# A change to a kernel

A Trainium2 kernel in raw Bass. Each change is traced through the code before it is run; then its result is given, and at the end why.

## The inputs

The reference program's inputs, by name, type and shape:

~~~text
x: float32 [32, 56, 256]
ctx_2048: float32 [32, 1500, 256]
mask_BxS2_bf1: bool [32, 1500]
mask_Bx1xSxS2_ff0: float32 [32, 1, 56, 1500]
L0_xattn_ln1_w: float32 [256]
L0_xattn_ln1_b: float32 [256]
L0_xattn_q_w: float32 [256, 256]
L0_xattn_q_b: float32 [256]
L0_xattn_k_w: float32 [256, 256]
L0_xattn_k_b: float32 [256]
L0_xattn_v_w: float32 [256, 256]
L0_xattn_v_b: float32 [256]
L0_xattn_cproj_w: float32 [256, 256]
L0_xattn_cproj_b: float32 [256]
L0_xattn_ln2_w: float32 [256]
L0_xattn_ln2_b: float32 [256]
L0_xattn_fc_w: float32 [256, 1024]
L0_xattn_fc_b: float32 [1024]
L0_xattn_proj_w: float32 [1024, 256]
L0_xattn_proj_b: float32 [256]
L1_xattn_Wq: float32 [256, 256]
L1_xattn_bq: float32 [256]
L1_xattn_Wk: float32 [256, 64]
L1_xattn_bk: float32 [64]
L1_xattn_Wv: float32 [256, 64]
L1_xattn_bv: float32 [64]
L1_xattn_Wo: float32 [256, 256]
L1_xattn_bo: float32 [256]
L1_xattn_gamma: float32 [256]
L1_xattn_beta: float32 [256]
~~~

## The kernel

This version passes the check below. Parts that the changes do not touch are left out, as marked.

~~~python
from contextlib import ExitStack
import numpy as np
import concourse.bass as bass
from concourse import mybir
F32 = mybir.dt.float32
BF16 = mybir.dt.bfloat16
U8 = mybir.dt.uint8
ALU = mybir.AluOpType
ACT = mybir.ActivationFunctionType
AX = mybir.AxisListType
B, LQ, D, LK = 32, 56, 256, 1500
TOK = B * LQ
# ... lines 13 to 18 left out
COLS = HU * LQ
SLOTS = NKT
# ... lines 21 to 24 left out
NMX = 3
STACK_DMAS = 9
SUB = 2 * LQ
CHUNK = 4 * SUB
NCHUNK = TOK // CHUNK
class Layer:
    def __init__(self, n, heads, kv_heads, eps):
        self.n, self.heads, self.kv, self.eps = n, heads, kv_heads, eps
        self.hd = D // heads
        self.ub = heads // HU
        self.upi = 2 * self.ub
        self.nu = B * self.ub
        self.hk = HU * kv_heads // heads
        self.m_row = 97 if n == 0 else 104
        self.kvd = kv_heads * self.hd
        self.second = 64 if n == 0 else LQ
        self.krows = min(128, self.kvd)
        self.scale = float(self.hd) ** -0.5
        if n == 0:
            self.events = {0: "V", 1: "V", 2: "V", 3: "m", 4: "V", 5: "V", 6: "K", 7: "V", 8: "K", 10: "K"}
        else:
            self.events = {3: "m", 5: "T", 8: "K"}
        self.npr = 3 if n == 0 else 4
        self.vt = NKT // self.ub
        self.v_copies = NKT if n == 0 else NCH
L0 = Layer(0, 16, 16, 1e-5)
L1 = Layer(1, 32, 8, 1e-6)
def wait(eng, sem, n, apart=False):
    if not isinstance(n, int):
        eng.wait_ge(sem, n)
        if apart:
            eng.nop(nofuse=True)
    elif n > 0:
        eng.wait_ge(sem, n)
def attention(nc, ly, q_stack, ctx_t, kmask, amask, wk, bk, wv, k_const, q_const, i2_d, ident_d, key_dram, o_t):
    P = f"a{ly.n}_"
    UB, UPI, NU, HD, HK, NPR = ly.ub, ly.upi, ly.nu, ly.hd, ly.hk, ly.npr
    NI = B // 2
    M = ly.m_row
    CR = 6 * HD
    VW = HD + 1
    OG = 2 if ly.n == 0 else 4
    VROW = ly.kv * VW
    first = ly.n == 0
    with ExitStack() as ctx:
        def sb(name, shape, dt):
            return ctx.enter_context(nc.sbuf_tensor(P + name, shape, dt))
        def pb(name, shape, dt=F32):
            return ctx.enter_context(nc.psum_tensor(P + name, shape, dt))
        def sem(name):
            return ctx.enter_context(nc.semaphore(P + name))
        stack_k = [sb(f"stack_k{i}", [128, HK, LKP], BF16) for i in range(4)]
        stack_q = [sb(f"stack_q{i}", [128, HU, LQ], BF16) for i in range(4)]
        ctxt = [sb(f"ctxt{i}", [128, KT, LK], F32) for i in range(2)]
        k32 = [sb(f"k32_{i}", [128, 4 * KP if first else LK], F32) for i in range(2)]
        k_rest = sb("k_rest", [128, 4 * KP if first else LK], F32)
        k_parts = [sb(f"k_parts{i}", [128, 3, LK], BF16) for i in range(2)]
        v_sb = [sb(f"v_sb{i}", [128, NKT, ly.kv, VW], F32) for i in range(2)]
        probs = [sb(f"probs{i}", [128, COLS], F32) for i in range(NPR)]
        ot_sb = [sb(f"ot_sb{i}", [128, OG, LQ], F32) for i in range(2)]
        w_sb = sb("w_sb", [128, KT, 2, ly.kvd], F32)
        bk_sb = sb("bk_sb", [128, 2], F32)
        ident = sb("ident", [128, 128], F32)
        identb = sb("identb", [128, 128], BF16)
        pair_max = [sb(f"pair_max{i}", [128, 4, NCH], F32) for i in range(2)]
        row_max = sb("row_max", [128, 4], F32)
        max_rest = sb("max_rest", [128, 4], F32)
        neg_parts = [sb(f"neg_parts{i}", [128, 4, 3], BF16) for i in range(2)]
        neg_rows = [sb(f"neg_rows{i}", [3, HU, LQ], BF16) for i in range(2)]
        if not first:
            v_t = [sb(f"v_t{i}", [128, LKP], F32) for i in range(2)]
        if first:
            kmask_sb = [sb(f"kmask{i}", [128, LK], U8) for i in range(2)]
            bias_row = [sb(f"bias_row{i}", [1, LK], BF16) for i in range(2)]
        else:
            mask_f = sb("mask_f", [128, LK], F32)
            mask_rest = sb("mask_rest", [128, LK], F32)
            mask_p = [sb(f"mask_p{i}", [128, LK], BF16) for i in range(2)]
            mask_p2 = [sb(f"mask_p2_{i}", [128, LK], BF16) for i in range(2)]
            mask_01 = [sb(f"mask_01_{i}", [128, LK], F32) for i in range(2)]
            stack_m = [sb(f"stack_m{i}", [128, LKP], BF16) for i in range(2)]
# ... lines 106 to 113 stand in the diff
        s_ctx = [sem(f"ctx_loaded{i}") for i in range(2)]
        s_kstore = [sem(f"key_parts_stored{i}") for i in range(2)]
        s_stack = [sem(f"stack_loaded{i}") for i in range(4)]
        s_neg = [sem(f"neg_rows_loaded{i}") for i in range(2)]
        s_ot = [sem(f"o_t_stored{i}") for i in range(2)]
        s_scored = sem("exp_tile_scored")
        s_exp = sem("exp_done")
        s_pv = sem("probs_used")
        s_otc = sem("o_t_copied")
        s_mxs = sem("max_tile_scored")
        s_mxd = sem("max_tile_reduced")
        s_rm = sem("row_max_steps")
        s_np = sem("neg_parts_done")
        s_pjf = sem("proj_bank_filled")
        s_vd = sem("value_tile_done")
        s_kd = sem("key_chunk_done")
        s_kp = sem("key_part_steps")
        s_vt = sem("value_chunk_copied")
        s_ng = sem("neg_rows_done")
        if first:
            s_bias = sem("bias_row_done")
        else:
            s_mf = sem("mask_loaded")
            s_ms = sem("mask_steps")
            s_m01 = sem("mask_01_done")
            s_m2 = sem("mask_p2_done")
            s_stm = sem("stack_m_loaded")
        def is_in(i, v, total=NU, per=UPI):
            return not isinstance(i, int) or 0 <= per * i + v < total
        def q(i, v, k):
            return (UPI // k) * i + v // k
        def keys_in(tile):
            return min(KP, LK - tile * KP)
        def chunk_len(n):
            return min(4 * KP, LK - 4 * KP * n)
        def chunk(n):
            return slice(4 * KP * n, 4 * KP * n + chunk_len(n))
        def pj_events(i, v, slot):
            found = []
            for e in ly.events.get(slot, ""):
                batch = v // UB
                if e == "m" and is_in(i, v + 1):
                    found.append(("m", 0))
                if e == "V" and is_in(i, batch + 1, B, 2):
                    n = [s for s in sorted(ly.events) if "V" in ly.events[s]].index(slot)
                    found.append(("V", (v % UB) * ly.vt + n))
                if e == "T" and v % UB < NCH and is_in(i, batch + 1, B, 2):
                    found.append(("T", v % UB))
                if e == "K" and is_in(i, batch + 2, B, 2):
                    if first:
                        found.append(("K", [s for s in sorted(ly.events) if "K" in ly.events[s]].index(slot)))
                    elif v % UB < NCH:
                        found.append(("K", v % UB))
            return found
        def all_events(i):
            return [(v, *e) for v in range(UPI) for s in range(SLOTS) for e in pj_events(i, v, s)]
# ... lines 170 to 175 stand in the diff
            with eng.Fori(1, NI - 2) as i:
                body(i)
            body(NI - 2)
            body(NI - 1)
        def stack_count(i, v):
            return 16 * STACK_DMAS * (q(i, v, 4) + 1)
        loads = [(w_sb[:, :, 0, :], wk.rearrange("(k p) n -> p k n", p=128)),
                 (w_sb[:, :, 1, :], wv.rearrange("(k p) n -> p k n", p=128)),
                 (bk_sb[0:ly.krows, 0:ly.kvd // ly.krows], bk[:]),
                 (ident[:], ident_d[:])]
        for s in range(4):
            loads.append((stack_k[s][128 - k_const.shape[0]:, :, 0:LK],
                          k_const.unsqueeze(1).to_broadcast([k_const.shape[0], HK, LK])))
# ... lines 189 to 195 stand in the diff
            eng.wait_ge(s_init, MEMSETS)
# ... lines 197 to 211 stand in the diff
                    if is_in(i, v + 3):
                        w = v + 3
                        s = w % 4
                        wb = w // UB
                        wait(sp, s_scored, SLOTS * (UPI * i + w - 3), apart=True)
                        if first:
                            wait(sp, s_kstore[w % 2], 16 * (q(i, w, 2) + 1), apart=True)
                            wait(sp, s_bias, 2 * i + wb + 1, apart=True)
                            sp.dma_start(stack_k[s][96:97, :, 0:LK],
                                         bias_row[wb % 2][:].unsqueeze(1).to_broadcast([1, HK, LK])
                                         ).then_inc(s_stack[s], 16)
                            src_k = key_dram[w % 4]
                        else:
                            wait(sp, s_kstore[wb % 2], 16 * (i + wb // 2 + 1), apart=True)
                            wait(sp, s_m2, 2 * i + wb + 1, apart=True)
                            sp.dma_start(stack_k[s][CR:CR + LQ, :, 0:LK],
                                         mask_p2[wb % 2][0:LQ, :].unsqueeze(1).to_broadcast([LQ, HK, LK])
                                         ).then_inc(s_stack[s], 16)
                            src_k = key_dram[wb % 2, (w % UB) * HK * HD:(w % UB + 1) * HK * HD]
                        src_k = src_k.rearrange("(d h) p n -> d p h n", d=HD)
                        col = (2 * i + wb) * LQ
                        for r in range(6):
                            sp.dma_start(stack_k[s][r * HD:(r + 1) * HD, :, 0:LK],
                                         src_k[:, K_PART[r]]).then_inc(s_stack[s], 16)
                        sp.dma_start(stack_q[s][0:CR, :, :],
                                     q_stack[w % UB, :, :, bass.ds(col, LQ)]).then_inc(s_stack[s], 16)
                        sp.dma_start(stack_q[s][M:M + 3, :, :],
                                     q_const[q_const.shape[0] - 3:, :].rearrange("p (h q) -> p h q", h=HU)).then_inc(s_stack[s], 16)
                    if is_in(i, v + 1):
                        w = v + 1
                        wait(sp, s_ng, UPI * i + w + 1, apart=True)
                        sp.dma_start(stack_q[w % 4][M:M + 3, :, :], neg_rows[w % 2][:]).then_inc(s_neg[w % 2], 16)
                    if not first and v % UB == 0 and is_in(i, b + 2, B, 2):
                        n = 2 * i + b + 2
                        wait(sp, s_m01, n, apart=True)
                        for h in range(2):
                            sp.dma_start(mask_f[h * LQ:(h + 1) * LQ, :], amask[n]).then_inc(s_mf, 16)
                    if not first and v % UB == 0 and is_in(i, b + 1, B, 2):
                        n = 2 * i + b + 1
                        wait(sp, s_m2, n + 1, apart=True)
                        wait(sp, s_scored, SLOTS * UB * (n - 1), apart=True)
                        for h in range(2):
                            sp.dma_start(stack_m[(b + 1) % 2][h * LQ:(h + 1) * LQ, 0:LK],
                                         mask_p[h][h * LQ:(h + 1) * LQ, :]).then_inc(s_stm, 16)
                    if v % UB == UB - 1 and is_in(i, b + 3, B, 2):
                        n = 2 * i + b + 3
                        if first:
                            wait(sp, s_vd, NKT * (n - 1), apart=True)
                        else:
                            wait(sp, s_kd, NCH * (n - 1), apart=True)
                            wait(sp, s_vt, NCH * (n - 1), apart=True)
                        load_ctx(n, (b + 1) % 2)
                    if first and is_in(i, v + 4):
                        w = v + 4
                        wait(sp, s_kp, KSTEPS * (UPI * i + w + 1), apart=True)
                        wait(sp, s_stack[w % 4], stack_count(i, w - 4), apart=True)
                        sp.dma_start(key_dram[w % 4], k_parts[w % 2][:]).then_inc(s_kstore[w % 2], 16)
            iterations(sp, body)
            for p in range(2):
                sp.wait_ge(s_ot[p], 16 * (NU // 2))
        @block.gpsimd
        def _(pool):
            for x in range(2):
                nc.gpsimd.memset(v_sb[x][:], 1.0).then_inc(s_init, 1)
            for x in range(4):
                nc.gpsimd.memset(stack_k[x][:, :, LK:LKP], 0.0).then_inc(s_init, 1)
            if not first:
                for t in (mask_f, mask_01[0], mask_01[1]):
                    nc.gpsimd.memset(t[:], 0.0).then_inc(s_init, 1)
                for x in range(2):
                    nc.gpsimd.memset(stack_m[x][:], 0.0).then_inc(s_init, 1)
                    nc.gpsimd.memset(v_t[x][:, LK:LKP], 0.0).then_inc(s_init, 1)
            ready(pool)
            def split_keys(i, w, x, n, slot, free):
                rows = ly.krows
                wait(pool, s_kd, NCH * (n + 1), apart=True)
                wait(pool, s_kstore[x], free, apart=True)
                src, rest, parts = k32[x][0:rows, :], k_rest[0:rows, :], k_parts[x][0:rows]
                nc.gpsimd.tensor_copy(parts[:, 0, :], src).then_inc(s_kp, 1)
                wait(pool, s_kp, 4 * n + 1, apart=True)
                nc.gpsimd.tensor_tensor(rest, src, parts[:, 0, :], ALU.subtract).then_inc(s_kp, 1)
                wait(pool, s_kp, 4 * n + 2, apart=True)
                nc.gpsimd.tensor_copy(parts[:, 1, :], rest).then_inc(s_kp, 1)
                wait(pool, s_kp, 4 * n + 3, apart=True)
                nc.gpsimd.tensor_tensor(parts[:, 2, :], rest, parts[:, 1, :], ALU.subtract).then_inc(s_kp, 1)
                wait(pool, s_kp, 4 * n + 4, apart=True)
                wait(pool, *slot, apart=True)
                return parts
            def body(i):
                for v in range(UPI):
                    b = v // UB
                    if not is_in(i, b + 2, B, 2):
                        continue
                    n = 2 * i + b + 2
                    if first:
                        if v % UB == 0:
                            wait(pool, s_ctx[b % 2], 32 * (i + b // 2 + 2), apart=True)
                            wait(pool, s_stack[(v + 1) % 4], stack_count(i, v + 1), apart=True)
                            nc.gpsimd.tensor_scalar(bias_row[b % 2][:], kmask_sb[b % 2][0:1, :], -1.0, BIG,
                                                    ALU.add, ALU.mult).then_inc(s_bias, 1)
                    elif v % UB == 0:
                        wait(pool, s_mf, 32 * (n + 1), apart=True)
                        wait(pool, s_stm, 32 * n, apart=True)
                        wait(pool, s_ms, 4 * n, apart=True)
                        nc.gpsimd.tensor_scalar(mask_f[:], mask_f[:], -BIG, None, ALU.max).then_inc(s_ms, 1)
                        wait(pool, s_ms, 4 * n + 1, apart=True)
                        nc.gpsimd.tensor_copy(mask_p[0][:], mask_f[:]).then_inc(s_ms, 1)
                        wait(pool, s_ms, 4 * n + 2, apart=True)
                        nc.gpsimd.tensor_tensor(mask_rest[:], mask_f[:], mask_p[0][:], ALU.subtract).then_inc(s_ms, 1)
                        wait(pool, s_ms, 4 * n + 3, apart=True)
                        nc.gpsimd.tensor_copy(mask_p[1][:], mask_rest[:]).then_inc(s_ms, 1)
                    elif v % UB == 1:
                        wait(pool, s_ms, 4 * n + 4, apart=True)
                        wait(pool, s_stack[(v + 2) % 4], stack_count(i, v + 2), apart=True)
                        nc.gpsimd.tensor_tensor(mask_p2[b % 2][:], mask_rest[:], mask_p[1][:],
                                                ALU.subtract).then_inc(s_m2, 1)
                    elif v % UB == 2:
                        parts = split_keys(i, v, b % 2, n, (s_stack[(v + 1) % 4], stack_count(i, v + 1)),
                                           16 * (i + b // 2 + 1))
                        pool.dma_start(key_dram[b % 2], parts).then_inc(s_kstore[b % 2], 16)
                    else:
                        wait(pool, s_m2, n + 1, apart=True)
                        wait(pool, s_mxd, SLOTS * UB * (n - 1), apart=True)
                        nc.gpsimd.tensor_tensor(mask_01[b % 2][:], mask_f[:], mask_p2[b % 2][:],
                                                ALU.subtract).then_inc(s_m01, 1)
            iterations(pool, body)
        @block.scalar
        def _(act):
            def drain_o(i, v):
                p = v % 2
                b = v // UB
                act.wait_ge(s_pv, SLOTS * (UPI * i + v + 1))
                wait(act, s_ot[p], 16 * q(i, v, 2))
                nc.scalar.copy(ot_sb[p][:], pv[p][:, 0:OG * LQ].rearrange("p (g q) -> p g q", g=OG)).then_inc(s_otc, 1)
                act.wait_ge(s_otc, UPI * i + v + 1)
# ... lines 347 to 353 stand in the diff
                                   pj[0:keys_in(n), 0:ly.kvd].rearrange("p (h d) -> p h d", d=HD)).then_inc(s_vd, 1)
                elif kind == "T":
                    nc.scalar.copy(v_sb[(b + 1) % 2][0:KP, 4 * n:4 * n + 4, :, 0:HD],
                                   pj[0:KP, 0:4 * ly.kvd].rearrange("p (t h d) -> p t h d", h=ly.kv, d=HD)).then_inc(s_vd, 1)
                else:
                    nc.scalar.copy(v_t[b % 2][64:128, chunk(n)], pj[64:128, 0:chunk_len(n)]).then_inc(s_vt, 1)
            def body(i):
                k = 0
                for v in range(UPI):
                    for slot in range(SLOTS):
                        if is_in(i, v):
                            t = SLOTS * (UPI * i + v) + slot
                            act.wait_ge(s_scored, t + 1)
                            wait(act, s_pv, t + 1 - NPR)
                            n = SLOTS * v + slot
                            nc.scalar.activation(probs[n % NPR][0:KP, :], ex[n % 2][0:KP, 0:COLS],
                                                 ACT.Exp).then_inc(s_exp, 1)
                        if slot == 2 and is_in(i, v) and is_in(i, v - 1):
                            drain_o(i, v - 1)
                        for kind, n in pj_events(i, v, slot):
                            if kind in "VT" or kind == "K" and not first:
                                bank_event(i, v, kind, n, k)
                            k += 1
            iterations(act, body)
# ... lines 378 to 391 stand in the diff
                        w, part = v + 4, k_parts[v % 2][:, :, chunk(n)]
                        key, rest = k32[0][:, 0:chunk_len(n)], k_rest[:, 0:chunk_len(n)]
                        done = KSTEPS * (UPI * i + w) + 4 * n
                        if n == 0:
                            wait(dve, s_kstore[w % 2], 16 * q(i, w, 2))
                        nc.vector.scalar_tensor_tensor(
                            out=key, in0=pj[:, 0:chunk_len(n)], scalar=bk_sb[:, w % UB:w % UB + 1],
                            in1=kmask_sb[b % 2][:, chunk(n)], op0=ALU.add, op1=ALU.mult).then_inc(s_kd, 1)
                        dve.wait_ge(s_kd, NCH * (UPI * i + w) + n + 1)
                        nc.vector.tensor_copy(part[:, 0], key).then_inc(s_kp, 1)
                        dve.wait_ge(s_kp, done + 1)
                        nc.vector.tensor_tensor(rest, key, part[:, 0], ALU.subtract).then_inc(s_kp, 1)
                        dve.wait_ge(s_kp, done + 2)
                        nc.vector.tensor_copy(part[:, 1], rest).then_inc(s_kp, 1)
                        dve.wait_ge(s_kp, done + 3)
                        nc.vector.tensor_tensor(part[:, 2], rest, part[:, 1], ALU.subtract).then_inc(s_kp, 1)
                    else:
                        if n == 0:
                            wait(dve, s_kp, 4 * (2 * i + b + 1))
                        r = ly.krows
                        nc.vector.tensor_scalar(k32[b % 2][0:r, chunk(n)], pj[0:r, 0:chunk_len(n)], bk_sb[0:r, 0:1],
                                                None, ALU.add).then_inc(s_kd, 1)
                else:
                    wait(dve, s_neg[(v + 1) % 2], 16 * q(i, v + 1, 2))
                    nc.vector.tensor_copy(
                        neg_rows[(v + 1) % 2][:].rearrange("p (a h) q -> p a h q", h=2),
                        pj[0:3, :].rearrange("p (a c) -> p a c", a=4)[:, :, 0:2 * ly.second].rearrange(
                            "p a (h q) -> p a h q", h=2)[:, :, :, 0:LQ]).then_inc(s_ng, 1)
            def body(i):
                k = 0
                for v in range(UPI):
                    for slot in range(SLOTS):
                        if is_in(i, v + 2):
                            w = v + 2
                            t = SLOTS * (UPI * i + w) + slot
                            pair, c = slot // NCH, slot % NCH
                            bank = mx[(SLOTS * w + slot) % NMX]
                            dst = pair_max[w % 2][:, pair, c:c + 1]
                            wait(dve, s_mxs, t + 1, apart=not first)
                            if first:
                                nc.vector.tensor_reduce(dst, bank[:, 0:CH], AX.X, ALU.max).then_inc(s_mxd, 1)
                            else:
                                wb = w // UB
                                if slot == 0 and w % UB == 0:
                                    wait(dve, s_m01, 2 * i + wb + 1, apart=True)
                                nc.vector.tensor_tensor_reduce(
                                    out=bank[:, 0:CH], in0=bank[:, 0:CH], in1=mask_01[wb % 2][:, c * CH:(c + 1) * CH],
                                    scale=1.0, scalar=-3.4028235e38, op0=ALU.add, op1=ALU.max,
                                    accum_out=dst).then_inc(s_mxd, 1)
                        for kind, n in pj_events(i, v, slot):
                            if kind in "mK":
                                bank_event(i, v, kind, n, k)
                            k += 1
                    if is_in(i, v + 2):
                        w = v + 2
                        g = 4 * (UPI * i + w)
                        parts = neg_parts[w % 2]
                        dve.wait_ge(s_mxd, SLOTS * (UPI * i + w + 1))
                        nc.vector.tensor_reduce(row_max[:], pair_max[w % 2][:], AX.X, ALU.max).then_inc(s_rm, 1)
                        dve.wait_ge(s_rm, g + 1)
                        wait(dve, s_ng, UPI * i + w - 1)
                        nc.vector.tensor_scalar(parts[:, :, 0], row_max[:], -1.0, None, ALU.mult).then_inc(s_rm, 1)
                        dve.wait_ge(s_rm, g + 2)
                        nc.vector.scalar_tensor_tensor(out=max_rest[:], in0=row_max[:], scalar=-1.0, in1=parts[:, :, 0],
                                                       op0=ALU.mult, op1=ALU.subtract).then_inc(s_rm, 1)
                        dve.wait_ge(s_rm, g + 3)
                        nc.vector.tensor_copy(parts[:, :, 1], max_rest[:]).then_inc(s_rm, 1)
                        dve.wait_ge(s_rm, g + 4)
                        nc.vector.tensor_tensor(parts[:, :, 2], max_rest[:], parts[:, :, 1],
                                                ALU.subtract).then_inc(s_np, 1)
            iterations(dve, body)
        @block.tensor
        def _(pe):
            ready(pe)
            pe.wait_ge(s_identb, 1)
            def exp_scores(i, v, slot):
                s, b = v % 4, v // UB
                k = SLOTS * v + slot
                bank = ex[k % 2]
                keys = slice(slot * KP, (slot + 1) * KP)
                if slot == 0:
                    pe.wait_ge(s_neg[v % 2], 16 * (q(i, v, 2) + 1))
                    if not first and v % UB == 0:
                        pe.wait_ge(s_stm, 32 * (2 * i + b + 1))
                wait(pe, s_exp, SLOTS * (UPI * i + v) + slot - 1)
                if first:
                    for h in range(HU):
                        mm = nc.tensor.matmul(bank[0:KP, h * LQ:(h + 1) * LQ], stack_k[s][:, h, keys],
                                              stack_q[s][:, h, :], start=True, stop=True, skip_group_check=True)
                else:
                    nc.tensor.matmul(bank[0:KP, 0:COLS], stack_m[b % 2][:, keys], i2[:], start=True, stop=False,
                                     skip_group_check=True)
                    for g in range(HK):
                        n = HU // HK
                        mm = nc.tensor.matmul(bank[0:KP, g * n * LQ:(g + 1) * n * LQ], stack_k[s][:, g, keys],
                                              stack_q[s][:, g * n:(g + 1) * n, :], start=False, stop=True,
                                              skip_group_check=True)
                mm.then_inc(s_scored, 1)
            def max_scores(i, w, slot):
                s = w % 4
                pair, c = slot // NCH, slot % NCH
                if slot == 0:
                    pe.wait_ge(s_stack[s], stack_count(i, w))
                wait(pe, s_mxd, SLOTS * (UPI * i + w) + slot + 1 - NMX)
                bank = mx[(SLOTS * w + slot) % NMX]
                keys = slice(c * CH, (c + 1) * CH)
                if first:
                    for h in range(2):
                        head = 2 * pair + h
                        mm = nc.tensor.matmul(bank[64 * h:64 * h + LQ, 0:CH], stack_q[s][:, head, :],
                                              stack_k[s][:, head, keys], start=True, stop=True,
                                              skip_group_check=True)
                else:
                    mm = nc.tensor.matmul(bank[0:2 * LQ, 0:CH], stack_q[s][:, 2 * pair:2 * pair + 2, :],
                                          stack_k[s][:, pair // 2, keys], start=True, stop=True)
                mm.then_inc(s_mxs, 1)
            def use_probs(i, v, slot):
                b = v // UB
                k = SLOTS * v + slot
                p = probs[k % NPR]
                bank = pv[v % 2]
                pe.wait_ge(s_exp, SLOTS * (UPI * i + v) + slot + 1)
                if slot == 0:
                    wait(pe, s_otc, UPI * i + v - 1)
                    if v % UB == 0:
                        pe.wait_ge(s_vd, ly.v_copies * (2 * i + b + 1))
                rows = keys_in(slot)
                if first:
                    for g in range(2):
                        for j in range(4):
                            head = 4 * g + j
                            mm = nc.tensor.matmul(bank[32 * j:32 * j + VW, g * LQ:(g + 1) * LQ],
                                                  v_sb[b % 2][0:rows, slot, (v % UB) * HU + head, :],
                                                  p[0:rows, head * LQ:(head + 1) * LQ],
                                                  start=(slot == 0 and g == 0), stop=(slot == SLOTS - 1),
                                                  skip_group_check=True)
                else:
                    for g in range(2):
                        j = 2 * (slot % 2) + g
                        mm = nc.tensor.matmul(bank[32 * j:32 * j + VW, 0:4 * LQ],
                                              v_sb[b % 2][0:rows, slot, 2 * (v % UB) + g, :],
                                              p[0:rows, g * 4 * LQ:(g + 1) * 4 * LQ],
# ... lines 534 to 545 stand in the diff
                    pe.wait_ge(s_vd, ly.v_copies * (2 * i + b + 1) + n + 1)
                elif kind == "K":
                    if not first:
                        pe.wait_ge(s_vt, NCH * (2 * i + b + 2) + n + 1)
                    pe.wait_ge(s_kd, NCH * (UPI * i + v + 4 if first else 2 * i + b + 2) + n + 1)
# ... lines 551 to 557 stand in the diff
                        mm = nc.tensor.matmul(pj[0:keys_in(n), 0:ly.kvd],
                                              ctxt[(b + 1) % 2][:, kt, n * KP:n * KP + keys_in(n)],
                                              w_sb[:, kt, 1, :], start=(kt == 0), stop=(kt == KT - 1))
                    mm.then_inc(s_pjf, 1)
                elif kind == "K":
                    if n == 0 and (not first or v % UB == 0):
                        pe.wait_ge(s_ctx[b % 2], (32 if first else 16) * (i + b // 2 + 2))
                    m = (v % UB) * 128 if first else 0
                    for kt in range(KT):
                        mm = nc.tensor.matmul(pj[:, 0:chunk_len(n)],
                                              w_sb[:, kt].rearrange("p a n -> p (a n)")[:, m:m + 128],
                                              ctxt[b % 2][:, kt, chunk(n)],
                                              start=(kt == 0), stop=(kt == KT - 1))
                    mm.then_inc(s_pjf, 1)
                elif kind == "T":
                    wait(pe, s_vt, NCH * (2 * i + b + 1) + n + 1, apart=True)
                    for t in range(4):
                        at = (4 * n + t) * KP
                        mm = nc.tensor.transpose(pj[0:KP, t * ly.kvd:(t + 1) * ly.kvd],
                                                 v_t[(b + 1) % 2][64:128, at:at + KP], ident[64:128, 64:128])
                    mm.then_inc(s_pjf, 1)
                else:
                    pe.wait_ge(s_np, UPI * i + v + 2)
                    for pair in range(4):
                        mm = nc.tensor.matmul(pj[0:3, pair * 128:(pair + 1) * 128], neg_parts[(v + 1) % 2][:, pair, :],
                                              identb[:], start=True, stop=True, skip_group_check=True)
                    mm.then_inc(s_pjf, 1)
            def body(i):
                k = 0
                for v in range(UPI):
                    for slot in range(SLOTS):
                        if is_in(i, v):
                            exp_scores(i, v, slot)
                        if is_in(i, v + 2):
                            max_scores(i, v + 2, slot)
                        for back in ((1,) if first else (2, 1) if slot % 2 == 0 else ()):
                            if slot > 0 and is_in(i, v):
                                use_probs(i, v, slot - back)
                            if slot == 0 and is_in(i, v - 1):
                                use_probs(i, v - 1, SLOTS - back)
                        for kind, n in pj_events(i, v, slot):
                            bank_event(i, v, kind, n, k)
                            k += 1
            iterations(pe, body)
            for back in ((1,) if first else (2, 1)):
                use_probs(NI - 1, UPI - 1, SLOTS - back)
class Chain:
    def __init__(self, eng, sem, per):
        self.eng, self.sem, self.per, self.n, self.i = eng, sem, per, 0, 0
    def begin(self, i):
        self.i, self.n = i, 0
    def add(self, ins):
        ins.then_inc(self.sem, 1)
        self.n += 1
    def sync(self, apart=False):
        wait(self.eng, self.sem, self.i * self.per + self.n, apart)
    def end(self):
        assert self.n == self.per, self.n
def iterations_of_two(eng, body):
    body(0)
    with eng.Fori(1, NCHUNK // 2) as i:
        body(i)
def row(v, n):
    return v.rearrange("(o n) -> o n", o=1).to_broadcast([128, n])
def on_rows(v):
    return v[0:SUB, :].unsqueeze(1).to_broadcast([SUB, 4, D])
def token_rows(t, c):
    return t[bass.ds(c * CHUNK, CHUNK), :].rearrange("(s p) d -> p s d", p=SUB)
def row_stats(nc, chain, x, eps, stats, aggr, inv_var):
    for s in range(4):
        chain.add(nc.vector.bn_stats(stats[0:SUB, s, :], x[0:SUB, s, :]))
    chain.sync(apart=True)
    for s in range(4):
        chain.add(nc.vector.bn_aggr(aggr[0:SUB, s, :], stats[0:SUB, s, :]))
    chain.sync()
    chain.add(nc.vector.tensor_scalar(inv_var[0:SUB, :], aggr[0:SUB, :, 1], eps, None, ALU.add))
    chain.sync()
    chain.add(nc.vector.reciprocal(inv_var[0:SUB, :], inv_var[0:SUB, :]))
    chain.sync()
def normalize(nc, chain, out, x, aggr, rstd):
# ... lines 638 to 651 left out
def columns_out(nc, chain, dst, banks, scale, bias):
    for kt in range(KT):
        src = banks[kt][:, 0:CHUNK]
        if scale is None:
            chain.add(nc.vector.tensor_scalar(dst[:, kt, :], src, bias[:, kt:kt + 1], None, ALU.add))
        else:
            chain.add(nc.vector.tensor_scalar(dst[:, kt, :], src, scale[:, kt:kt + 1], bias[:, kt:kt + 1],
                                              ALU.mult, ALU.add))
    chain.sync()
def add_rows(nc, chain, dst, banks, x):
    for r in range(2):
        chain.add(nc.vector.tensor_tensor(dst[0:SUB, 2 * r:2 * r + 2, :],
# ... lines 664 to 706 left out
def store_queries(sp, ly, q_stack, parts, c, s_out):
    rows = HU * ly.hd
    tiles = q_stack.rearrange("(m e) c h t -> e m c h t", e=128 // rows)
    for r in range(6):
        for e in range(128 // rows):
            dst = tiles[e, :, r * ly.hd:(r + 1) * ly.hd, :, bass.ds(c * CHUNK, CHUNK)]
            sp.dma_start(dst.rearrange("m d h t -> (d h) m t"),
                         parts[e * rows:(e + 1) * rows, Q_PART[r], :, :]).then_inc(s_out, 16)
def first_queries(nc, x_d, ln_w, ln_b, wq, bq, ident_d, q_stack):
    with ExitStack() as ctx:
# ... lines 717 to 730 left out
        banks = [[ctx.enter_context(nc.psum_tensor(f"q_b{x}_{k}", [128, 512], F32)) for k in range(4)] for x in range(2)]
# ... lines 732 to 736 left out
        loads = [(w[:], wq.rearrange("(k p) n -> p k n", p=128)), (lw[:], ln_w[:]), (lb[:], ln_b[:]),
# ... lines 738 to 741 left out
        def _(sp):
            for x in range(2):
                sp.dma_start(x_sb[x][0:SUB], token_rows(x_d, x)).then_inc(s_x[x], 16)
            for dst, src in loads:
                sp.dma_start(dst, src).then_inc(s_w, 16)
# ... lines 747 to 767 left out
        def _(dve):
            chain = Chain(dve, s_dve, 2 * 22)
            dve.wait_ge(s_w, 16 * len(loads))
# ... lines 771 to 792 left out
        def _(pe):
            pe.wait_ge(s_w, 16 * len(loads))
# ... lines 795 to 803 left out
def middle(nc, x_d, o_t, bv, wc, bc, ln_w, ln_b, wf, bf, wp, bp, wq1, bq1, ident_d, gather_d, hidden_d, q_stack):
    H, HD = L0.heads, L0.hd
    G = H // 4
    MF = INNER // 128
    with ExitStack() as ctx:
# ... lines 809 to 814 left out
        x_sb, ot_sb = two("x", [128, 4, D]), two("ot", [128, G, CHUNK])
# ... lines 816 to 829 left out
        banks = [[ctx.enter_context(nc.psum_tensor(f"m_b{x}_{k}", [128, 512], F32)) for k in range(4)] for x in range(2)]
# ... lines 831 to 841 left out
        loads = [(ident[:], ident_d[:]), (gather[:], gather_d[:]), (bc_sb[:], row(bc, D)), (bv_sb[:], bv[:]),
# ... lines 843 to 849 left out
        def _(sp):
            def load_sums(x, c):
                sp.dma_start(ot_sb[x][:], o_t[:, :, bass.ds(c * CHUNK, CHUNK)]).then_inc(s_in[x], 16)
# ... lines 853 to 866 left out
            for dst, src in loads:
                sp.dma_start(dst, src).then_inc(s_w, 16)
# ... lines 869 to 882 left out
        def _(act):
            act.wait_ge(s_w, 16 * len(loads))
# ... lines 885 to 894 left out
        def _(dve):
            chain = Chain(dve, s_dve, 2 * 40)
            dve.wait_ge(s_w, 16 * len(loads))
# ... lines 898 to 942 left out
        def _(pe):
            pe.wait_ge(s_w, 16 * len(loads))
            def body(i):
                for x in range(2):
                    wait(pe, s_q, 2 * i + x - 1, apart=True)
                    pe.wait_ge(s_in[x], 32 * i + 32)
                    gather_sums(nc, banks[x], ot_sb[x], gather).then_inc(s_tp, 1)
# ... lines 950 to 977 left out
def last(nc, hidden_d, o_t, bv, wo, bo, gamma, beta, ident_d, gather_d, out_d):
    H, HD = L1.heads, L1.hd
    G = H // 2
    with ExitStack() as ctx:
# ... lines 982 to 987 left out
        x_sb, ot_sb = two("x", [128, 4, D]), two("ot", [128, G, CHUNK])
# ... lines 989 to 996 left out
        banks = [[ctx.enter_context(nc.psum_tensor(f"l_b{x}_{k}", [128, 512], F32)) for k in range(4)] for x in range(2)]
# ... lines 998 to 1002 left out
        loads = [(ident[:], ident_d[:]), (gather[:], gather_d[:]), (bo_sb[:], row(bo, D)), (bv_sb[:], bv[:]),
# ... lines 1004 to 1006 left out
        def _(sp):
            def load_sums(x, c):
                sp.dma_start(ot_sb[x][:], o_t[:, :, bass.ds(c * CHUNK, CHUNK)]).then_inc(s_in[x], 16)
# ... lines 1010 to 1016 left out
            for dst, src in loads:
                sp.dma_start(dst, src).then_inc(s_w, 16)
# ... lines 1019 to 1041 left out
        def _(dve):
            chain = Chain(dve, s_dve, 2 * 29)
            dve.wait_ge(s_w, 16 * len(loads))
# ... lines 1045 to 1074 left out
        def _(pe):
            pe.wait_ge(s_w, 16 * len(loads))
            def body(i):
                for x in range(2):
                    wait(pe, s_hid, 2 * i + x - 1, apart=True)
                    pe.wait_ge(s_in[x], 32 * i + 32)
                    gather_sums(nc, banks[x], ot_sb[x], gather).then_inc(s_tp, 1)
# ... lines 1082 to 1088 left out
def build(nc, a, out):
    def scratch(name, shape, dt=F32):
        return nc.dram_tensor(name, shape, dt, kind="Internal").ap()
# ... lines 1092 to 1111 left out
def layouts(inputs, bf16):
# ... lines 1113 to 1131 left out
    a["amask"] = np.ascontiguousarray(inputs["mask_Bx1xSxS2_ff0"]).reshape(B, LQ, LK)
# ... lines 1133 to 1138 left out
    eye = np.tile(np.eye(LQ), (1, HU))
# ... lines 1140 to 1146 left out
    q1[0:LQ] = eye
    i2 = np.zeros((128, COLS))
    i2[0:LQ] = eye
    i2[LQ:2 * LQ] = eye
# ... lines 1151 to 1153 left out
def kernel(**inputs):
# ... lines 1155 to 1158 left out
    args = {n: nc.dram_tensor("in_" + n, v.shape, mybir.dt.from_np(v.dtype), kind="ExternalInput").ap()
            for n, v in arrays.items()}
    out = nc.dram_tensor("out_0", (TOK, D), F32, kind="ExternalOutput").ap()
    build(nc, args, out)
    r = _run(nc, [{"in_" + n: v for n, v in arrays.items()}], core_ids=[0])
    return r.results[0]["out_0"].reshape(B, LQ, D)
~~~

## The check

Each version is built for the chip and then run in the instruction-level simulator with its race detector on. The run must end, and the outputs must be finite and agree with the reference within bounds. A version can fail by a data race, a semaphore race, a deadlock, NaN or inf, wrong values, a read of memory that it has not written, or a refusal by the build. The simulator fills memory that was never written with NaN and refuses most reads of bytes that still belong to an earlier tile.

## Change 1, to the kernel above

~~~diff
--- before.py
+++ after.py
@@ -106,8 +106,9 @@
             i2 = sb("i2", [128, COLS], BF16)
         mx = [pb(f"mx{i}", [128, 512]) for i in range(NMX)]
         ex = [pb(f"ex{i}", [128, 512]) for i in range(2)]
-        pv = [pb(f"pv{i}", [128, 512]) for i in range(2)]
-        pj = pb("pj", [128, 512])
+        pv_bank = pb("pv", [128, 2, 256])
+        pv = [pv_bank[:, i] for i in range(2)]
+        pjs = [pb(f"pj{i}", [128, 512]) for i in range(2)]
         s_const = sem("const_loaded")
         s_init = sem("init_done")
         s_identb = sem("identb_done")
@@ -170,6 +171,9 @@
         PJ_BEFORE, PJ_PER = len(all_events(-1)), len(all_events(0))
         def pj_base(i):
             return 0 if isinstance(i, int) and i < 0 else PJ_PER * i + PJ_BEFORE
+        def pj_bank(i, k):
+            assert PJ_PER % 2 == 0
+            return pjs[(k if isinstance(i, int) and i < 0 else PJ_BEFORE + k) % 2]
         def iterations(eng, body):
             body(-1)
             body(0)
@@ -189,7 +193,7 @@
             loads.append((stack_q[s][CR:, :, :], q_const.rearrange("p (h q) -> p h q", h=HU)))
         if not first:
             loads.append((i2[:], i2_d[:]))
-        MEMSETS = 11 if first else 18
+        MEMSETS = 10 if first else 17
         KSTEPS = 4 * NCH
         def ready(eng):
             eng.wait_ge(s_const, 16 * len(loads))
@@ -197,15 +201,15 @@
         block = ctx.enter_context(nc.Block())
         @block.sync
         def _(sp):
-            for dst, src in loads:
-                sp.dma_start(dst, src).then_inc(s_const, 16)
-            ready(sp)
             def load_ctx(n, x):
                 sp.dma_start(ctxt[x][:], ctx_t[n].rearrange("(k p) s -> p k s", p=128)).then_inc(s_ctx[x], 16)
                 if first:
                     sp.dma_start(kmask_sb[x][:], kmask[n].rearrange("(o s) -> o s", o=1).to_broadcast([128, LK])
                                  ).then_inc(s_ctx[x], 16)
             load_ctx(0, 0)
+            for dst, src in loads:
+                sp.dma_start(dst, src).then_inc(s_const, 16)
+            ready(sp)
             def body(i):
                 for v in range(UPI):
                     b = v // UB
@@ -347,7 +351,7 @@
                 g = OG * (v % UB)
                 act.dma_start(o_t[:, g:g + OG, bass.ds((2 * i + b) * LQ, LQ)], ot_sb[p][:]).then_inc(s_ot[p], 16)
             def bank_event(i, v, kind, n, k):
-                b = v // UB
+                b, pj = v // UB, pj_bank(i, k)
                 act.wait_ge(s_pjf, pj_base(i) + k + 1)
                 if kind == "V":
                     nc.scalar.copy(v_sb[(b + 1) % 2][0:keys_in(n), n, :, 0:HD],
@@ -378,14 +382,13 @@
             drain_o(NI - 1, UPI - 1)
         @block.vector
         def _(dve):
-            for x in range(2):
-                nc.vector.memset(pv[x][:], 0.0).then_inc(s_init, 1)
+            nc.vector.memset(pv_bank[:], 0.0).then_inc(s_init, 1)
             for x in range(NMX):
                 nc.vector.memset(mx[x][:], 0.0).then_inc(s_init, 1)
             ready(dve)
             nc.vector.tensor_copy(identb[:], ident[:]).then_inc(s_identb, 1)
             def bank_event(i, v, kind, n, k):
-                b = v // UB
+                b, pj = v // UB, pj_bank(i, k)
                 dve.wait_ge(s_pjf, pj_base(i) + k + 1)
                 if kind == "K":
                     if first:
@@ -534,12 +537,12 @@
                                               start=(slot < 2), stop=(slot >= SLOTS - 2), skip_group_check=True)
                 mm.then_inc(s_pv, 1)
             def proj_free(i, k):
-                if k > 0:
-                    v, kind, n = all_events(i)[k - 1]
+                if k > 1:
+                    v, kind, n = all_events(i)[k - 2]
                 elif isinstance(i, int) and i < 0:
                     return
                 else:
-                    v, kind, n = all_events(i - 1 if isinstance(i, int) else i)[-1]
+                    v, kind, n = all_events(i - 1 if isinstance(i, int) else i)[k - 2]
                     v -= UPI
                 b = v // UB
                 if kind in "VT":
@@ -551,7 +554,7 @@
                 else:
                     pe.wait_ge(s_ng, UPI * i + v + 2)
             def bank_event(i, v, kind, n, k):
-                b = v // UB
+                b, pj = v // UB, pj_bank(i, k)
                 proj_free(i, k)
                 if kind == "V":
                     for kt in range(KT):
~~~

### Trace

1. The diff, hunk by hunk:
   - Allocation: `pv` becomes two 256-column halves of one bank, `pv_bank`. `pj` becomes two banks, `pjs`.
   - `pj_bank(i, k)` is new and picks a bank by event parity.
   - `MEMSETS` goes 11 to 10 and 18 to 17.
   - Sync queue: `load_ctx(0, 0)` moves ahead of the constant loads and of `ready(sp)`.
   - The scalar, vector and tensor `bank_event` take `pj` from `pj_bank`.
   - Vector: one memset of `pv_bank` replaces two.
   - `proj_free` looks at event k-2 instead of k-1.

2. PSUM space. `mx` takes 3 banks, `ex` 2, `pv_bank` 2*256*4 = 2048 bytes = 1, and `pjs` 2. The total is 8 banks of 8. The widest pv use is `0:4 * LQ` = 224 columns in layer 1 and 2*56 = 112 in layer 0, both inside 256. Each half lies in one bank, so the operands are legal.

3. Memset count. Layer 0: pool 2+4 = 6, vector 1+3 = 4, sum 10. Layer 1: pool 2+4+3+4 = 13, vector 4, sum 17. Both match `MEMSETS`.

4. Event parity. `COLS` of 448 columns fits HU = 8, and 1500 keys in 12 tiles fit KP = 125. Layer 0 has UPI = 4 and, per unit, 6 V + 1 m + 3 K = 10 events, so `PJ_PER` = 40. Before it, i = -1 gives 12 K, 12 V (v = 2, 3) and 1 m, so `PJ_BEFORE` = 25. The last event there is k = 24, bank 0; the next is (25+0)%2 = 1. Alternation holds. Layer 1: 8 m + 6 T + 6 K = 20, before it 6+3+1 = 10, last k = 9 in bank 1, then bank 0. Both `PJ_PER` are even, so the symbolic loop keeps parity. Scalar and vector both advance k for every event, as PE does, so all three name the same bank.

5. Does `proj_free` cover the bank reuse? At k = 0 it takes `[-2]` of the previous iteration, at k = 1 `[-1]`, with `v -= UPI`; for k > 1 the entry is k-2 of the same iteration. For i = -1 and k = 0 or 1 it returns, and those banks are fresh. For i = NI-1 the previous list, for NI-2, is full: the largest K batch is 2(NI-2)+1+2 = 31 < 32. The waited increments (`s_vd`, `s_kd`, `s_vt`, `s_ng`) sit on the instructions that read that event's bank. The reuse is closed.

6. Was the k-1 wait ordering anything else? `v_sb` reuse: the V event at slot 0 follows `use_probs(i, v - 1, SLOTS - back)` on PE, and matmuls complete in program order, so `s_pjf` carries it. `neg_parts` has its own `wait(dve, s_ng, UPI * i + w - 1)`. `v_t` is rewritten by scalar copies queued after the T copies, which waited for the transposes through `s_pjf`. Context loads wait on `s_vd`, or on `s_kd` and `s_vt`. No dependency is lost.

7. The moved `load_ctx(0, 0)` writes `ctxt[0]`, and `kmask_sb[0]` in layer 0. No memset touches either, and PE and pool still wait on `s_ctx`. The constants still count on `s_const`. This closes.

8. Accumulation bits in the shared pv bank. A start flag clears bits over the whole bank in the written quadrants. Are units U-1 and U ever open together? PE runs `use_probs(i, v - 1, 11)` at slot 0, and unit U's slot 0 only at slot 1 (layer 0) or slot 2 (layer 1). Unit U-1 is finished by then, and only bits are cleared, not data. In layer 0 the g = 1 matmul after the g = 0 start finds clear bits and overwrites. In layer 1 slots 0 and 1 start quadrants 0,1 and 2,3 once each. The values are right in PE order.

9. Who reads one half while PE writes the other? The scalar engine does: `nc.scalar.copy(ot_sb[p][:], pv[p][:, 0:OG * LQ]...)` reads all 128 partitions of unit U-1's half. Its wait is `s_pv >= SLOTS * U`. PE's guard before writing unit U is `wait(pe, s_otc, UPI * i + v - 1)`, i.e. `s_otc >= U - 1`, which covers drains of units 0..U-2 only. That suited separate banks; the drain of U-1 would need `s_otc >= U`.

10. Does `s_exp` close it instead? The scalar queue for unit U is exp 0, exp 1, exp 2, `drain_o(U-1)`, exp 3. In layer 0 PE's `use_probs(U, 2)`, at slot 3, waits for `s_exp >= 12U + 3`, which is exp 2, ahead of the drain. Only `use_probs(U, 3)` needs exp 3, queued after it. So the matmuls of tiles 0, 1 and 2 have no edge from the drain, and the drain's wait of 12U has no edge from them.

11. Numbers, U = 1: the drain of unit 0 needs `s_pv` 12. PE's unit 1 needs `s_otc >= 0`, no wait at all, and `s_exp` 13, 14, 15. When exp 2 raises `s_exp` to 15, it releases eight matmuls into `pv[1]`, columns 256 to 367, at partitions 32j..32j+16. The same queue goes straight on to copy `pv[0]`, columns 0 to 111. The accesses may overlap in time as well as being unordered. A middle unit, U = 6, has `s_otc >= 5` with the drain of unit 5 raising it to 6: the same gap. At the very end `drain_o(NI - 1, UPI - 1)` has no later unit, so only that one is safe.

12. Are different columns enough? The Trainium skill's PSUM page says two different engines on one bank and 32-partition quadrant at once collide even on disjoint columns, with a TensorE write against a ScalarE read included. PE writes all four quadrants and the copy reads all four. Layer 1 has the same gap: tiles 0 and 1 of unit U wait only for exp 0 and 1.

13. Other sharing. The two `pjs` banks are separate, so PE filling one while scalar or vector reads the other is legal. The `pv_bank` memset precedes PE through `ready(pe)`.

14. Weighing. The double projection bank, the counts and the accumulation flags hold. The shared pv bank leaves the PE write of unit U unordered with the scalar drain of unit U-1, from the second unit of layer 0 on. Values would be right by address, so what remains uncertain is only whether the detector judges whole banks; the conflict itself is present on every schedule. The forecast is a PSUM bank conflict between tensor and scalar engines.

Verdict before the run: it fails with a data race (chance of passing: 10 in 100).

### Result

The version failed with a data race.

~~~text
PsumBankConflict: PSUM bank conflict (core 0): Activation READ(a0_pv) and the earlier PE WRITE(a0_pv) both use PSUM bank 5, partitions 0-31, and nothing orders them: the earlier instruction is PE instruction #433 and engine Activation is only synchronized with PE instructions through #426.
Prior Instruction I-3816 :  PE Matmult out=[dt.float32@a0_pv_set+312:[[512, 17], [1, 56]]] in=[dt.float32@a0_probs1_set+224:[[448, 128], [1, 56]], dt.float32@a0_v_sb0_set+476:[[3264, 128], [1, 17]]] start_tensor_calc=False stop_tensor_calc=False tile_size=(128, 32) tile_position=(0, 0) 
Current Instruction I-946 : ACT TensorCopy wait:S[a0_probs_used]>=12 out=[dt.float32@a0_ot_sb0_set:[[112, 128], [1, 112]]] in=[dt.float32@a0_pv_set:[[512, 128], [1, 112]]]  update:S[a0_o_t_copied]++1
~~~

## Trying a fix

Steps 9 to 11 found it: Activation's drain waits `a0_probs_used` >= 12, reaching PE #426; unit 1's PE #433 writes column 312 of the same bank 5. One repair is to finish each drain before PE's next unit, and place it before exp 2, otherwise PE and Activation deadlock.

~~~diff
--- before.py
+++ after.py
@@ -373,5 +373,5 @@
                             nc.scalar.activation(probs[n % NPR][0:KP, :], ex[n % 2][0:KP, 0:COLS],
                                                  ACT.Exp).then_inc(s_exp, 1)
-                        if slot == 2 and is_in(i, v) and is_in(i, v - 1):
+                        if slot == 1 and is_in(i, v) and is_in(i, v - 1):
                             drain_o(i, v - 1)
                         for kind, n in pj_events(i, v, slot):
@@ -516,5 +516,5 @@
                 pe.wait_ge(s_exp, SLOTS * (UPI * i + v) + slot + 1)
                 if slot == 0:
-                    wait(pe, s_otc, UPI * i + v - 1)
+                    wait(pe, s_otc, UPI * i + v)
                     if v % UB == 0:
                         pe.wait_ge(s_vd, ly.v_copies * (2 * i + b + 1))
~~~

PE now writes unit U only after drain U-1, and that drain already follows all 12U probability uses. At slot 1 the drain needs only exp 1, PE's slot 0 work and, through `s_ot`, the store of the drain two units before, all issued ahead of `use_probs(U, 0)` in either layer, so no cycle forms. Counts, memsets and the eight banks stay unchanged. The remaining risk is a fault in the projection double bank that the first message hid; the recounted k-2 waits make that unlikely. Chance of passing: 90 in 100.

The patched version passed the check.

The run confirms the new `s_otc` count together with the drain's move. No run tested either hunk alone, and nothing ran on a chip. The patch cures the fault, keeps both projection banks and gives up overlap between the drain and the next unit's first tiles. Two corrections: "reaching PE #426" belongs to exp 2's `s_scored` wait of 15, while count 12 ends at unit 0. "Otherwise PE and Activation deadlock" holds in layer 0 only.

## Why change 1 failed

The deciding rule is stated by the message and by the Trainium skill's PSUM page: a TensorE write and a ScalarE read conflict per bank and quadrant, even on disjoint columns. If they overlap, that page reports error 1004 and mostly wrong data in the read, so a chip would be exposed too. Before the change, `pv[0]` and `pv[1]` were separate banks, so the looser count was enough.

The trace in hindsight. The forecast was right, and steps 9 and 10 decided it.

Step 4, "fit KP = 125", is false: the message's operands span 128 partitions for a full tile, so KP is 128. 12 tiles still cover 1500 keys. Step 4 also took HU = 8 and the 12 tiles from left-out lines. The message's row sizes, 448 = 8*56 and 3264 = 12*272, bear these two out.

Step 10 speaks of the drain's wait of 12U alone, and of that wait it is true. For tile 0 of layer 0 the drain is ordered all the same: the queue passed exp 2, whose `s_scored` wait of 12U + 3 follows `use_probs` of tile 0 on PE. In that layer tiles 1 and 2 are the unordered ones, and the operands in the message are those of tile 1.

The result settles step 14's doubt: the checker judges whole banks by quadrant. The message reports layer 0 alone, so no run showed the same gap in layer 1. The patched version's guard closes it there too.

To carry over. When two double-buffered PSUM tiles are merged into one bank, recount each cross-engine wait for the bank and quadrant instead of the half: where the two touch a common quadrant, as here, the writer of unit U and the reader of U-1 must be ordered, in this patch by making the writer wait for the reader. Then check that this reader is not queued behind work that needs the blocked writer.
